# A change to a kernel

A Trainium2 kernel in raw Bass for eight cores. Each change is traced through the code before it is run; then its result is given, and at the end why.

## The inputs

From the reference program:

~~~python
kernel_name = 'mk_decoder_postln_d2_seqx_r8_97d042'
~~~

The reference program's inputs, by name, type and shape, before any split over the cores:

~~~text
x: float32 [32, 100, 256]
ctx_512: float32 [32, 1444, 64]
L0_attn_Wq: float32 [256, 256]
L0_attn_bq: float32 [256]
L0_attn_Wk: float32 [256, 256]
L0_attn_bk: float32 [256]
L0_attn_Wv: float32 [256, 256]
L0_attn_bv: float32 [256]
L0_attn_Wo: float32 [256, 256]
L0_attn_bo: float32 [256]
L0_xattn_Wq: float32 [256, 256]
L0_xattn_Wkv_expand: float32 [512, 64]
L0_xattn_Wout: float32 [256, 256]
L0_ffn_W1: float32 [1024, 256]
L0_ffn_W2: float32 [256, 1024]
L1_attn_w_norm: float32 [256]
L1_attn_w_qkv: float32 [384, 256]
L1_attn_w_out: float32 [256, 256]
L1_xattn_Wq: float32 [2048, 256]
L1_xattn_w_kc_q: float32 [16, 128, 192]
L1_xattn_w_kc_kv: float32 [16, 128, 64]
L1_xattn_W_qr: float32 [16, 192, 64]
L1_xattn_W_kr: float32 [16, 64, 64]
L1_xattn_Wo: float32 [256, 2048]
L1_ffn_w_gate: float32 [1024, 256]
L1_ffn_w_up: float32 [1024, 256]
L1_ffn_w_down: float32 [256, 1024]
~~~

## The kernel

This version passes the check below. Parts that the changes do not touch are left out, as marked.

~~~python
from contextlib import ExitStack
import numpy as np
import concourse.bass as bass
from concourse import mybir
F32 = mybir.dt.float32
F16 = mybir.dt.float16
BF16 = mybir.dt.bfloat16
ALU = mybir.AluOpType
ACT = mybir.ActivationFunctionType
AX = mybir.AxisListType
P = 128
CORES = 8
BY_BATCH = ("x", "ctx_512")
SLOTS = 4
HALF = SLOTS // 2
D = 256
DC = D // P
FF = 1024
FC = FF // P
LAT = 64
H0, HD0 = 16, 16
H1, KV1, HD1 = 32, 8, 8
HX, KX, QX, RX = 16, 128, 192, 64
QH = QX // 2
NKEY = 1444
NCH = 12
KP = -(-NKEY // NCH)
LASTK = NKEY - (KP - 1) * NCH
EPS = 1e-5
MAGIC = 12582912.0
QMAX, QMIN = 32767.0, -32768.0
ACT_SCALE = 0.1
PART1 = 4 * HD1
NEG = -1.0e30
HPB = 4
VROWS = P // HPB
SUM_ROW = HD0
NPIECE = 3
UH = 4
UNITS = HX // UH
PAIRS = NCH // 2
CPIECE = NCH // NPIECE
FRONT = (["xT0", "qk0", "v0", "kv_x0", "out_a0", "ln1", "xT1", "q_x0"]
# ... lines 44 to 48 left out
LAG = 1
LONG_LAG = 3
GROW = "hid_a"
SHRINK = "quant_xT"
STARTS = [t for t, stage in enumerate(FRONT) if not isinstance(stage, tuple) or stage[2] == "turn" or stage[1:] == (0, "scores")]
GROUPS = [FRONT[lo:hi] for lo, hi in zip(STARTS, STARTS[1:] + [len(FRONT)])]
def group_of(stage):
    return next(g for g, group in enumerate(GROUPS) if stage in group)
def lag_of(g):
    grown = max(0, g - group_of(GROW) + 1)
    shrunk = max(0, g - group_of(SHRINK) + 1)
    return max(LAG, min(LONG_LAG, LAG + grown) - shrunk)
def front_order():
    taken = 0
    for g in range(len(GROUPS)):
        for stage in GROUPS[g]:
            for j in range(HALF):
                yield stage, j
        while taken < g + 1 - lag_of(g):
            for stage in GROUPS[taken]:
                for j in range(HALF, SLOTS):
                    yield stage, j
            taken += 1
LATE = [stage for group in GROUPS[len(GROUPS) - LAG:] for stage in group]
def chunk_keys(c):
    return KP if c < LASTK else KP - 1
def chunk_at(c):
    return c * KP if c < LASTK else LASTK * KP + (c - LASTK) * (KP - 1)
def shape_constants(T):
    ident = np.eye(P, dtype=np.float32)
    causal = np.where(np.tril(np.ones((T, T), bool)), 0.0, NEG).astype(np.float32)
    def heads_of_rows(width):
        return (np.arange(P)[:, None] // width == np.arange(P // width)[None, :]).astype(np.float32)
    def picked(hd):
        picks = np.zeros((P, HPB, hd + 1), np.float32)
        for h in range(HPB):
            for d in range(hd):
                picks[h * VROWS + d, h, d] = 1.0
            picks[h * VROWS + SUM_ROW, h, hd] = 1.0
        return picks
# ... lines 89 to 91 left out
    cos1 = np.tile(np.concatenate([c, c], 1), (1, H1 + KV1)).astype(np.float32)
    sin1 = np.tile(np.concatenate([-s, s], 1), (1, H1 + KV1)).astype(np.float32)
# ... lines 94 to 101 left out
def decoder_kernel(nc, a):
    B, T, _ = a["x"].shape
    assert B == SLOTS and T <= P and HPB * T <= 512
    UQ = UH * T
    HU = UQ // 2
    with ExitStack() as ctx:
        def sb(name, shape, dt=F32):
            return ctx.enter_context(nc.sbuf_tensor(name, shape, dt))
        sems = {}
        def sem(name):
            if name not in sems:
                sems[name] = ctx.enter_context(nc.semaphore(name))
            return sems[name]
        ident = sb("ident_sb", [P, P])
        ident_b = sb("ident_b", [P, P], BF16)
        ident_h = sb("ident_h", [P, P], F16)
        ident_m = sb("ident_m", [P, P], F16)
        ones = sb("ones", [P, P])
# ... lines 120 to 142 left out
        NQKV = (H1 + 2 * KV1) * HD1
# ... lines 144 to 149 left out
        def per_slot(name, shape, dt=F32):
            return [sb(f"{name}{j}", shape, dt) for j in range(SLOTS)]
# ... lines 152 to 167 left out
        score_room = sb("scores", [P, SLOTS, HPB * T])
        scores = [score_room[0:T, j].rearrange("t (h k) -> t h k", h=HPB) for j in range(SLOTS)]
# ... lines 170 to 187 left out
        normed = attn
# ... lines 189 to 197 left out
        q_odd = [sb(f"q_odd{i}", [P, HU], F16) for i in range(2)]
        pmax = sb("pmax", [T, UH, NPIECE])
        umax = sb("umax", [T, UH], F16)
        prob_ring = sb("prob_ring", [P, 4, 2, UQ])
# ... lines 202 to 214 left out
        def part(rows, *shape):
            n = int(np.prod(shape))
            at = used[0]
            used[0] += n
            views = [r[0:rows, at:at + n] for r in room]
            if len(shape) == 2:
                views = [w.rearrange("p (a b) -> p a b", a=shape[0]) for w in views]
            return views
# ... lines 223 to 229 left out
        qrkr = part(QH, 2, LAT)
        cqk = part(KX, LAT)
        psum = ctx.enter_context(nc.psum_tensor("psum", [P, 8, 512], F32))
        SCORE = (0, 1)
        ACC = 2
        WORK = (3, 4, 5, 6, 7)
        LATE_BANKS = (5, 6, 7)
        front_bank = [psum[:, b, :] for b in (0, 5, 6, 7)]
        PVC = HPB * T
        def group_keys(j):
            return rot[j][:, H1 * HD1:].rearrange("t (g d) -> t g d", g=KV1).unsqueeze(2)\
                .broadcast_to([T, KV1, H1 // KV1, HD1])
# ... lines 242 to 256 left out
        ROTATE_AT = [FRONT[FRONT.index(first) + n] for first in (("x0", H0 // HPB - 1, "turn"), ("a1", 0, "turn"))
                     for n in range(4)]
        ROTATE_STEPS = range(6, 30, 3)
        ROUND_AT = "hid_b"
        PREP_FROM = "ln3"
        PREP_TO = "out_a1"
        PREP_SLOTS = (1, 3)
        prep_points = [(stage, j) for stage, j in front_order() if j in PREP_SLOTS
                       and FRONT.index(PREP_FROM) <= FRONT.index(stage) < FRONT.index(PREP_TO)]
        PREPARE = {prep_points[n * len(prep_points) // (3 * HX)]: n for n in range(3 * HX)}
        assert len(PREPARE) == 3 * HX
        def half_sem(name, j):
            return sem(f"{name}_{'ab'[j // HALF]}")
        def need(eng, name, j, r=0, R=1):
            eng.wait_ge(sem(name), j * R + r + 1)
        step_count = {"vector_step": 0, "pool_step": 0}
        def after_step(eng, name):
            step_count[name] += 1
            eng.wait_ge(sem(name), step_count[name])
        def need_round(eng, name, j, r, R):
            eng.wait_ge(half_sem(name, j), r * HALF + j % HALF + 1)
        EARLY_KEYS = {(("a1", 2 * n, "values"), SLOTS - 1): n for n in range(NPIECE)}
        EARLY_BANKS = (2, 4)
        def early_bank(n):
            return psum[:, EARLY_BANKS[n % len(EARLY_BANKS)], :]
        NORMS = ("ln1", "ln2", "ln3", "ln4")
        XNORMS = ("ln5", "final")
        def need_nth(eng, name, j, tag, tags):
            if tags is XNORMS:
                eng.wait_ge(sem(name), norm_order.index((tag, j, 0)) + 1)
            else:
                eng.wait_ge(half_sem(name, j), tags.index(tag) * HALF + j % HALF + 1)
        def norm_sem(name, j):
            return sem(name) if name.startswith("xnorm") else half_sem(name, j)
        NU = SLOTS * UNITS
        NPAIR = NU * PAIRS
        SUM_OPS = PAIRS
        def added(g):
            U, p = divmod(g, PAIRS)
            return U * SUM_OPS + max(p, 1)
        EARLY_HEADS = HX // 2 // UNITS * (UNITS - 1)
        MAX_AT = (0, 4, 6, 8, 10, UH * NPIECE, UH * NPIECE)
        def maxima_of(U, lo, hi):
            return [("max", U, k) for k in range(lo, hi)]
        FFN = [("gate", 0), ("up", 0), ("gate", 1), ("up", 1)]
        def between(U, p):
            uses = []
            j, u = divmod(U, UNITS)
            if p == 1 and U >= 1:
                uses.append([("sums", U - 1, 0)])
            if U + 1 < NU:
                uses += [maxima_of(U + 1, k, k + 2) for k in range(MAX_AT[p], MAX_AT[p + 1], 2)]
            if p == 3 and u == 0 and j > 0:
                uses.append([("out", j - 1, 0)])
            if u == 1 and j > 0 and p == 0:
                uses.append([("flip", j - 1, 0)])
            if u == 1 and 0 < j < SLOTS - 1 and 0 < p <= len(FFN):
                uses.append([(FFN[p - 1][0], j - 1, FFN[p - 1][1])])
            if u == 2 and 0 < j < SLOTS - 1 and p == 1:
                uses.append([("down", j - 1, 0)])
            if u == UNITS - 2 and 1 <= p <= NPIECE and 0 < j < SLOTS - 1:
                uses.append([("keys", j + 1, p - 1)])
            if p == 0 and u == UNITS - 2 and j + 1 < SLOTS:
                uses.append([("turn", j + 1, 0)])
            return uses
        def unit_items(g):
            U, p = divmod(g, PAIRS)
            j, u = divmod(U, UNITS)
            uses = between(U, p)
            chunks = [("chunk", n, 0) for n in (2 * g + 2, 2 * g + 3) if n < NU * NCH]
            late = [("out_begin", j, 0)] if g == NPAIR - 2 else []
            if g in ROTATE_STEPS:
                late.append(("rotate", 0, HALF * 4 + ROTATE_STEPS.index(g)))
            everything = [use for group in uses for use in group]
            if p == 0:
                items = chunks + [("pair", g, 0)] + everything + late
            elif p < PAIRS - 1:
                first, second, rest = uses[0] if uses else [], uses[1] if len(uses) > 1 else [], \
                    [use for group in uses[2:] for use in group]
                items = chunks[:1] + first + chunks[1:] + second + [("pair", g, 0)] + rest + late
            else:
                items = [("row", U + 1, 0)] if U + 1 < NU else []
                items += [("pair", g, 0), ("context", U, 0)] + chunks + everything
                items += [("query", U + 2, 0)] if U + 2 < NU else []
                items += late
            if j > 0 and (u, p) in NORM_AT and (j < SLOTS - 1 or u == 0):
                items.append((NORM_AT[u, p], j - 1, 0))
            return items
        NORM_AT = {(0, 3): "ln5", (0, 4): "ln5_end", (2, 1): "final", (2, 3): "final_end"}
        def opening():
            late = [("front", j, stage) for stage in LATE for j in range(HALF, SLOTS)]
            ends = [("front_end", j, 0) for j in range(SLOTS)]
            return ends[:1] + [("turn", 0, 0), ("ones", 1, 0)] + late + [("query", 0, 0)] + ends[1:] \
                + maxima_of(0, 0, UH * NPIECE) + [("row", 0, 0), ("query", 1, 0)] \
                + [("keys", 1, n) for n in range(NPIECE)] + [("chunk", 0, 0), ("chunk", 1, 0)]
        def tail():
            i, j = SLOTS - 2, SLOTS - 1
            return [("sums", NU - 1, 0), ("gate", i, 0), ("up", i, 0), ("out", j, 0), ("ln5", j, 0), ("gate", i, 1),
                    ("up", i, 1), ("ln5_end", j, 0), ("flip", j, 0), ("down", i, 0), ("gate", j, 0), ("final", i, 0),
                    ("up", j, 0), ("final_end", i, 0), ("gate", j, 1), ("up", j, 1), ("down", j, 0), ("final", j, 0),
                    ("final_end", j, 0)]
        ITEMS = opening() + [x for g in range(NPAIR) for x in unit_items(g)] + tail()
        norm_order = [item for item in ITEMS if item[0] in XNORMS]
        USES = ("keys", "query", "max", "row", "sums", "out", "flip", "gate", "up", "down", "turn")
        numbers = {x: n for n, x in enumerate(x for x in ITEMS if x[0] in USES and x[:2] != ("turn", 0))}
        switch = ITEMS.index(("front_end", SLOTS - 1, 0))
        before, last_in, bank_of = {}, {}, {}
        held = None
        for at, item in enumerate(ITEMS):
            if item in numbers and item not in bank_of or item[0] == "out_begin":
                free = [b for b in WORK if b != held and (at > switch or b not in LATE_BANKS)]
                b = min(free, key=lambda b: (last_in.get(b, -1), b))
                if item[0] == "out_begin":
                    item, held = ("out",) + item[1:], b
                before[item], bank_of[item], last_in[b] = last_in.get(b), b, numbers[item]
            elif item in bank_of:
                held = None
        def work_bank(item):
            return psum[:, bank_of[item], :]
        @block.sync
        def _(sp):
# ... lines 378 to 380 left out
            def load(pairs, name):
                for dst, src in pairs:
                    sp.dma_start(dst[:], src).then_inc(sem(name), 16)
# ... lines 384 to 387 left out
            def load_head(h):
                i = h % 2
                if h >= 2:
                    sp.wait_ge(sem("head_weights_used"), h - 1)
                for dst, src in ((w128_h[i], a["head_w128"][h]), (w96_h[i], a["head_w96"][h]), (w64_h[i], a["head_w64"][h])):
                    sp.dma_start(dst, src).then_inc(sem(f"head_weights{i}"), 16)
# ... lines 394 to 405 left out
                load_head(h)
            for j in (HALF - 1, SLOTS - 1):
                need(sp, "out_f0", j)
            for dst, src in late_loads:
                sp.dma_start(dst, src).then_inc(sem("late_weights"), 16)
            for j in range(SLOTS):
                need(sp, "final", j)
                sp.dma_start(a["out"][j], y[j][:]).then_inc(sem("stored"), 16)
            sp.wait_ge(sem("stored"), 16 * B)
        @block.tensor
        def _(pe):
            def mm(out, lhsT, rhs, start=True, stop=True):
                return nc.tensor.matmul(out, lhsT, rhs, start=start, stop=stop)
            pe.wait_ge(sem("constants_set"), 1)
            pe.wait_ge(sem("x_in"), 48)
            def prepare_head(n):
                h, third = divmod(n, 3)
                i = h % 2
                at = h % 2 * LAT
                if third == 0:
                    pe.wait_ge(sem(f"head_weights{i}"), 16 * 3 * (h // 2 + 1))
                    if h >= 1:
                        pe.wait_ge(sem("head_stored"), h)
                    for c in range(2):
                        last = mm(psum[0:QH, 1, c * LAT:(c + 1) * LAT], qrT_h[i][:, c * QH:(c + 1) * QH], krT_h[i])
                    last.then_inc(sem("qrkr"), 1)
                elif third == 1:
                    mm(psum[at:at + LAT, 3, 0:D], kckv_h[i], woT_h[i])
                    pe.wait_ge(sem("qrkr_sb"), h + 1)
                    for c in range(2):
                        last = mm(psum[0:KX, 1, 2 * LAT:3 * LAT], kcqT_h[i][:, c, :], qrkr[i][:, c, :], c == 0, c == 1)
                    last.then_inc(sem("cqk"), 1)
                else:
                    pe.wait_ge(sem("cqk_sb"), h + 1)
                    for c in range(DC):
                        last = mm(psum[:, 3, D + c * LAT:D + (c + 1) * LAT], wq_h[i][:, c * P:(c + 1) * P], cqk[i])
                    last.then_inc(sem("head_weights_used"), 1)
            def flip(out, src, dtype=F32):
                for c in range(DC):
                    last = nc.tensor.transpose(out[:, c * T:(c + 1) * T], src[:, c * P:(c + 1) * P],
                                               (ident if dtype == F32 else ident_b)[0:T, 0:T])
                return last
            def project(out, lhsT, rhs, chunks):
                for c in range(chunks):
                    last = mm(out, lhsT[:, c, :], rhs[:, c, :], c == 0, c == chunks - 1)
                return last
            def feature_major(out, w, src, cols):
                for n, m in enumerate(cols):
                    for c in range(DC):
                        last = mm(out[:, n * T:(n + 1) * T], w[:, c, m * P:(m + 1) * P], src[:, c, :],
                                  c == 0, c == DC - 1)
                return last
            def attention_round(j, stage):
                tag, r, half = stage
                heads, groups, hd, picks = (H0, H0, HD0, picks0) if tag == "x0" else (H1, KV1, HD1, picks1)
                R = heads // HPB
                bank = front_bank[j]
                if half == "scores":
                    if r == 0:
                        need(pe, "x0_qT" if tag == "x0" else "kT1_sb", j)
# ... lines 466 to 468 left out
                    need_round(pe, tag + "_kblock", j, r, R)
                    mm(bank[0:T, 0:HPB * T], ident_b[0:T, 0:T], mask[:], True, False)
                    if tag == "x0":
                        last = mm(bank[0:T, 0:HPB * T], qT[j][:, r // (P // HD0 // HPB), :],
                                  kblock[j][:, r % 2, :, :], False, True)
                    else:
                        last = mm(bank[0:T, 0:HPB * T], qpartsT[j][:, r, :], kblock1[j][:, r % 2, :, :], False, True)
                    last.then_inc(half_sem(tag + "_scores", j), 1)
                elif half == "values":
# ... lines 478 to 480 left out
                    for h in range(HPB):
                        last = mm(bank[h * VROWS:(h + 1) * VROWS, PVC:PVC + T], vaug[j][:, (r * HPB + h) * groups // heads, :],
                                  probsT[j][:, h, :])
                    last.then_inc(half_sem(tag + "_values", j), 1)
                else:
                    if half == "turn":
                        need_round(pe, tag + "_shifted", j, r, R)
                        for h in range(HPB):
                            last = nc.tensor.transpose(bank[0:T, h * T:(h + 1) * T], scores[j][:, h, :],
                                                       ident[0:T, 0:T])
                    if r > 0:
                        need_round(pe, tag + "_outT", j, r - 1, R)
                        last = mm(bank[0:T, PVC:PVC + HPB * (hd + 1)], outT[j], picks[:].rearrange("p h d -> p (h d)"))
                    last.then_inc(half_sem(tag + "_turned", j), 1)
            def front(j, stage):
# ... lines 496 to 498 left out
                elif stage == "xT0":
                    mm(bank[0:LAT, DC * T:(DC + 1) * T], ctx_head[:, j, :], ident[0:T, 0:T])
                    flip(bank, xf[j]).then_inc(sem("xT0"), 1)
                elif stage == "qk0":
# ... lines 503 to 509 left out
                elif stage == "kv_x0":
                    need(pe, "phi_v", j, 1, 2)
                    pe.wait_ge(sem("x0_weights"), 16 * len(x0_loads))
                    for m in range(DC):
                        mm(bank[:, m * T:(m + 1) * T], w_x0kv[:, m * P:(m + 1) * P], ctx_headT[j][:])
                    mm(bank[0:T, DC * T:DC * T + D], ctx_headT[j][:], w_x0kv[:, D:2 * D]).then_inc(sem("kv_x0"), 1)
                elif stage == "out_a0":
                    need(pe, "context0", j)
# ... lines 518 to 546 left out
                elif stage == "out_f0":
                    need(pe, "gelu", j)
                    project(bank[0:T, 0:D], hid[j], w_f0b, FC).then_inc(sem("out_f0"), 1)
                elif stage == "quant_xT":
                    need(pe, "quant_x", j)
                    flip(bank.bitcast(BF16), quant[j], BF16).then_inc(sem("quant_xT"), 1)
                elif stage == "qkv1":
                    need(pe, "quant_xT_sb", j)
                    project(bank[0:T, 0:NQKV], quantT[j], w_qkv_i, DC).then_inc(sem("qkv1"), 1)
                elif stage in ("qT1", "kT1"):
                    need(pe, "low1", j)
                    if stage == "kT1":
                        need(pe, "qT1_sb", j)
                    src = (qparts if stage == "qT1" else kparts)[j][:].rearrange("t h s d -> t (h s d)")
                    for r in range(H1 // HPB):
                        last = nc.tensor.transpose(bank.bitcast(F16)[:, r * T:(r + 1) * T],
                                                   src[:, r * P:(r + 1) * P], ident_h[0:T, 0:T])
                    last.then_inc(sem(stage), 1)
                elif stage == "quant_oT":
                    need(pe, "quant_o", j)
                    flip(bank.bitcast(BF16), quant[j], BF16).then_inc(sem("quant_oT"), 1)
                elif stage == "out_a1":
                    need(pe, "quant_oT_sb", j)
                    project(bank[0:T, 0:D], quantT[j], w_out_i, DC).then_inc(sem("out_a1"), 1)
            def project_heads(out, j, first, end):
                pe.wait_ge(sem("unit_out"), j * UNITS + end * UNITS // (HX // 2))
                for h in range(first, end):
                    last = mm(out[0:T, 0:D], ctxn[h // UH][:, h % UH * T:(h % UH + 1) * T], out_w[:, h, :],
                              h == 0, h == HX // 2 - 1)
                return last
            def turn_keys(out, j, k):
                for c in range(k * CPIECE, (k + 1) * CPIECE):
                    K, at = chunk_keys(c), chunk_at(c) - chunk_at(k * CPIECE)
                    last = nc.tensor.transpose(out[0:LAT, at:at + K], key[j][0:K, c, :], ident[0:K, 0:K])
                return last
            def early_keys(k):
                need(pe, "keys_rotated", 0)
                if k >= len(EARLY_BANKS):
                    pe.wait_ge(sem("early_low"), k - len(EARLY_BANKS) + 1)
                turn_keys(early_bank(k), 0, k).then_inc(sem("early_keys"), 1)
            def take(item):
                if before[item] is not None:
                    pe.wait_ge(sem("work_free"), before[item] + 1)
                elif bank_of[item] in LATE_BANKS:
                    need(pe, "ln4", SLOTS - 1)
                return work_bank(item)
            def score_chunk(n):
                U, c = divmod(n, NCH)
                j = U // UNITS
                if c == 0:
                    need(pe, "key_ones", j)
                    pe.wait_ge(sem("row_copied"), (U + 1))
                if n >= len(SCORE):
                    pe.wait_ge(sem("chunk_exp"), n - len(SCORE) + 1)
                K, at = chunk_keys(c), chunk_at(c)
                out = psum[0:K, SCORE[n % len(SCORE)], 0:UQ]
                mm(out, keyT_hi[j][:, at:at + K], q_hl[U % 2][:], True, False)
                mm(out, keyT_lo[j][:, at:at + K], q_hm[U % 2][:], False, True).then_inc(sem("chunk_scores"), 1)
            def value_pair(g):
                U, p = divmod(g, PAIRS)
                pe.wait_ge(sem("chunk_exp"), (2 * g + 2))
                if p == 0 and U >= 1:
                    pe.wait_ge(sem("context_copied"), U)
                for s in range(2):
                    c = 2 * p + s
                    K = chunk_keys(c)
                    for half in range(2):
                        last = mm(psum[half * LAT:(half + 1) * LAT, ACC, 0:HU], key[U // UNITS][0:K, c, :],
                                  prob[g % 4][0:K, s, half * HU:(half + 1) * HU], c == 0, c == NCH - 1)
                last.then_inc(sem("pairs_used"), 1)
            def walk(items):
                for item in items:
                    what, i, k = item
                    if item == ("out", SLOTS - 1, 0):
                        out = work_bank(item)
                    elif item in numbers:
                        out = take(item)
                    if what == "front":
                        front(i, k)
                    elif what == "out_begin":
                        project_heads(take(("out", i, 0)), i, 0, EARLY_HEADS)
                    elif what == "chunk":
                        score_chunk(i)
                    elif what == "pair":
                        value_pair(i)
                    elif what == "turn":
                        need(pe, "ln4", i)
                        if i == 0:
                            flip(front_bank[0], x[i]).then_inc(sem("xT4"), 1)
                        else:
                            flip(out, x[i]).then_inc(sem("work_ready"), 1)
                    elif what == "keys":
                        need(pe, "keys_rotated", i)
                        turn_keys(out, i, k).then_inc(sem("work_ready"), 1)
                    elif what == "query":
                        j, u = divmod(i, UNITS)
                        if u < 2:
                            need(pe, "xT4_sb", j)
                        for pair in range(UH // 2):
                            h = u * UH + 2 * pair
                            for c in range(DC):
                                last = mm(out[:, pair * T:(pair + 1) * T],
                                          score_w[:, c, h:h + 2, :].rearrange("p h l -> p (h l)"),
                                          xTx[j][:, c, :], c == 0, c == DC - 1)
                        last.then_inc(sem("work_ready"), 1)
                    elif what == "max":
                        j = i // UNITS
                        if k == 0:
                            pe.wait_ge(sem("q_high"), (i + 1))
                        pair, piece, odd = k // 2 // NPIECE, k // 2 % NPIECE, k % 2
                        lo, hi = chunk_at(piece * CPIECE), chunk_at((piece + 1) * CPIECE)
                        rows = slice(odd * LAT, (odd + 1) * LAT)
                        q = (q_odd if odd else q_hm)[i % 2][rows, pair * T:(pair + 1) * T]
                        mm(out[0:T, 0:hi - lo], q, keyT_hi[j][rows, lo:hi]).then_inc(sem("work_ready"), 1)
                    elif what == "row":
                        pe.wait_ge(sem("umax"), (i + 1))
                        for h in range(UH):
                            last = mm(out[LAT:LAT + 1, h * T:(h + 1) * T], umax[:, h:h + 1], ident_m[0:T, 0:T])
                        last.then_inc(sem("work_ready"), 1)
                    elif what == "sums":
                        if i < NU - 1:
                            pe.wait_ge(sem("prob_sum"), (i + 1) * SUM_OPS)
                            parts = [ptotal]
                        else:
                            pe.wait_ge(sem("prob_sum"), i * SUM_OPS + PAIRS - 2)
                            pe.wait_ge(sem("chunk_exp"), 2 * NPAIR)
                            parts = [psums[:, 0], psums[:, 1], prob[(NPAIR - 1) % 4][:, 0], prob[(NPAIR - 1) % 4][:, 1]]
                        for n, part_of in enumerate(parts):
                            K = KP if n < 2 else chunk_keys(NCH - 1)
                            for half in range(2):
                                last = mm(out[half * LAT:(half + 1) * LAT, 0:HU], ones[0:K, 0:LAT],
                                          part_of[0:K, half * HU:(half + 1) * HU], n == 0, n == len(parts) - 1)
                        last.then_inc(sem("work_ready"), 1)
# ... lines 680 to 686 left out
                        pe.wait_ge(sem("late_weights"), 16 * len(late_loads))
                        feature_major(out, w_f1g if what == "gate" else w_f1u, xTf, range(k * HPB, (k + 1) * HPB))\
                            .then_inc(sem("work_ready"), 1)
                    elif what == "down":
                        for c in range(FC):
                            if c % HPB == 0:
                                pe.wait_ge(sem("work_free"), numbers[("up", i, c // HPB)] + 1)
                            last = mm(out[0:T, 0:D], fhid[:, c // HPB, c % HPB * T:(c % HPB + 1) * T], w_f1d[:, c, :],
                                      c == 0, c == FC - 1)
                        last.then_inc(sem("work_ready"), 1)
            for stage, j in front_order():
                if (stage, j) == (ROUND_AT, 0):
                    pe.wait_ge(sem("wabs"), 1)
                    mm(psum[:, 3, 0:2], ones[:], wstat[:, 0:2]).then_inc(sem("wabs_sum"), 1)
                front(j, stage)
                if (stage, j) in PREPARE:
                    prepare_head(PREPARE[stage, j])
                if (stage, j) in EARLY_KEYS:
                    early_keys(EARLY_KEYS[stage, j])
            pe.wait_ge(sem("head_stored"), HX)
            walk(ITEMS)
        @block.scalar
        def _(act):
            def run(out, in_, func=ACT.Copy, **kw):
                return nc.scalar.activation(out, in_, func, **kw)
            def measure_weights():
                act.wait_ge(sem("a1_weights"), 16 * len(a1_loads))
                run(wtmp, w_qkv[:], ACT.Abs, accum_out=wstat[:, 0:1]).then_inc(sem("wabs_qkv"), 1)
                act.wait_ge(sem("wabs_qkv"), 1)
                run(wtmp[:, :, 0:D], w_out[:], ACT.Abs, accum_out=wstat[:, 1:2]).then_inc(sem("wabs"), 1)
            def prepare_head(n):
                h, third = divmod(n, 3)
                i = h % 2
                at = h % 2 * LAT
                if third == 0:
                    act.wait_ge(sem("qrkr"), h + 1)
                    run(qrkr[i].rearrange("p c d -> p (c d)"), psum[0:QH, 1, 0:2 * LAT]).then_inc(sem("qrkr_sb"), 1)
                elif third == 1:
                    act.wait_ge(sem("cqk"), h + 1)
                    run(cqk[i], psum[:, 1, 2 * LAT:3 * LAT]).then_inc(sem("cqk_sb"), 1)
                else:
                    if h == 0:
                        act.wait_ge(sem("wround"), 6)
                    act.wait_ge(sem("head_weights_used"), h + 1)
                    run(out_w[at:at + LAT, h // UH * 2 + h % UH // 2, :], psum[at:at + LAT, 3, 0:D])
                    run(score_w[:, :, h, :], psum[:, 3, D:D + DC * LAT].rearrange("p (c d) -> p c d", c=DC))\
                        .then_inc(sem("head_stored"), 1)
            def two(src):
                return src[:, 0:DC * T].rearrange("p (c t) -> p c t", c=DC)
            def front(j, stage):
                bank = front_bank[j]
                if isinstance(stage, tuple):
                    tag, r, half = stage
                    R, hd = (H0 // HPB, HD0) if tag == "x0" else (H1 // HPB, HD1)
                    if half == "values":
                        need_round(act, tag + "_values", j, r, R)
                        run(outT[j], bank[:, PVC:PVC + T]).then_inc(half_sem(tag + "_outT", j), 1)
                    elif half != "scores":
                        need_round(act, tag + "_turned", j, r, R + 1)
                        if half == "turn":
                            run(probsT[j][:], bank[0:T, 0:HPB * T].rearrange("p (h t) -> p h t", h=HPB), ACT.Exp,
                                scale=hd ** -0.5).then_inc(half_sem(tag + "_exp", j), 1)
# ... lines 749 to 780 left out
                elif stage == "normed":
                    need(act, "ln3", j)
                    run(normed[j][:], xf[j][:], ACT.Square, accum_out=stat[j][:, 10:11]).then_inc(sem("squares"), 1)
                elif stage in ("quant_xT", "quant_oT"):
                    need(act, stage, j)
# ... lines 786 to 798 left out
            def copy_keys(j, k, w):
                lo, hi = chunk_at(k * CPIECE), chunk_at((k + 1) * CPIECE)
                run(keyT_hi[j][0:LAT, lo:hi], w[0:LAT, 0:hi - lo])
                run(keyT_hi[j][LAT:P, lo:hi], w[0:LAT, 0:hi - lo]).then_inc(sem("key_again"), 1)
            def early_keys(k):
                need(act, "a1_v", 0)
                act.wait_ge(sem("early_keys"), k + 1)
                copy_keys(0, k, early_bank(k))
            def exp_chunk(n):
                g, s = divmod(n, 2)
                act.wait_ge(sem("chunk_scores"), (n + 1))
                if g >= 4:
                    act.wait_ge(sem("pairs_used"), (g - 3))
                    act.wait_ge(sem("prob_sum"), added(g - 4))
                K = chunk_keys(n % NCH)
                run(prob[g % 4][0:K, s, :], psum[0:K, SCORE[n % len(SCORE)], 0:UQ], ACT.Exp).then_inc(sem("chunk_exp"), 1)
            def walk(items):
                for item in items:
# ... lines 817 to 821 left out
                    elif what == "context":
                        act.wait_ge(sem("pairs_used"), (i + 1) * PAIRS)
                        u = i % UNITS
                        run(ctxn[u // 2][:, u % 2 * HU:(u % 2 + 1) * HU], psum[:, ACC, 0:HU]).then_inc(sem("context_copied"), 1)
                    elif item == ("turn", 0, 0):
                        act.wait_ge(sem("xT4"), 1)
                        run(xTx[0][:], two(front_bank[0])).then_inc(sem("xT4_sb"), 1)
                    elif what in ("turn", "keys", "query", "flip", "gate"):
# ... lines 830 to 835 left out
                        elif what == "query":
                            even, odd = w[0:LAT, 0:HU], w[LAT:P, 0:HU]
                            run(q_hm[i % 2][0:LAT, 0:HU], even)
                            run(q_odd[i % 2][LAT:P, :], odd).then_inc(sem("q_high"), 1)
                            run(q_hm[i % 2][0:LAT, HU:UQ], odd)
                            run(q_hl[i % 2][0:LAT, 0:HU], even)
                            run(q_hl[i % 2][0:LAT, HU:UQ], odd).then_inc(sem("q_again"), 1)
                        elif what == "flip":
                            run(xTf[:], two(w)).then_inc(sem("xT5_sb"), 1)
# ... lines 845 to 856 left out
        def _(dve):
            V = nc.vector
# ... lines 859 to 882 left out
            def variance(j, tag, tags, name, t, st):
                V.bn_stats(st[:, 0:6], t[:]).then_inc(sem("vector_step"), 1)
                after_step(dve, "vector_step")
                V.bn_aggr(st[:, 6:8], st[:, 0:6]).then_inc(norm_sem(name + "_var", j), 1)
            def normalise(j, tag, tags, name, out, t, st):
                need_nth(dve, name + "_rstd", j, tag, tags)
                V.tensor_scalar(out[:], t[:], st[:, 6:7], st[:, 9:10], ALU.subtract, ALU.mult).then_inc(sem(tag), 1)
            def residual(j, ready, tag):
                need(dve, ready, j)
                V.tensor_tensor(xf[j][:], front_bank[j][0:T, 0:D], xf[j][:], ALU.add).then_inc(sem("vector_step"), 1)
                after_step(dve, "vector_step")
                variance(j, tag, NORMS, "norm", xf[j], stat[j])
            def attention_round(j, stage):
                tag, r, half = stage
                heads, hd = (H0, HD0) if tag == "x0" else (H1, HD1)
                R = heads // HPB
# ... lines 899 to 935 left out
            def front(j, stage):
# ... lines 937 to 963 left out
                elif stage == "out_f0":
                    residual(j, "out_f0", "ln3")
                elif stage in ("ln1", "ln2", "ln3"):
                    normalise(j, stage, NORMS, "norm", xf[j], xf[j], stat[j])
                elif stage in ("hid_a", "hid_b"):
# ... lines 969 to 973 left out
                    if half:
# ... lines 975 to 978 left out
                        V.tensor_scalar(hid[j][:], hid[j][:], MAGIC, ACT_SCALE, ALU.subtract, ALU.mult)\
                            .then_inc(sem("grid"), 1)
                elif stage == "quant_x":
                    need(dve, "rms", j)
                    dve.wait_ge(sem("rotary"), 16 * len(rotary_loads))
                    scaled = V.scalar_tensor_tensor(out=normed[j][:], in0=xf[j][:], scalar=stat[j][:, 13:14],
                                                    in1=w_norm[:], op0=ALU.mult, op1=ALU.mult)
                    if j % HALF == HALF - 1:
                        scaled.then_inc(sem("vector_step"), 1)
                        after_step(dve, "vector_step")
                        quantise((j - 1, j), normed, 6, "quant_x")
                elif stage == "qkv1":
                    need(dve, "qkv1", j)
                    V.tensor_scalar(qkv[j][:], bank[0:T, 0:NQKV], stat[j][:, 11:12], None, ALU.mult)\
                        .then_inc(sem("qkv1_sb"), 1)
                elif stage == "rope":
                    need(dve, "rot_sin", j)
                    n = (H1 + KV1) * HD1
                    V.tensor_tensor(qkv[j][:, 0:n], qkv[j][:, 0:n], cos1[:], ALU.mult).then_inc(sem("vector_step"), 1)
                    after_step(dve, "vector_step")
                    V.tensor_tensor(rot[j][:], rot[j][:], qkv[j][:, 0:n], ALU.add).then_inc(sem("rotated"), 1)
                elif stage == "low1":
                    need(dve, "high1", j)
                    q = rot[j][:, 0:H1 * HD1].rearrange("t (h d) -> t h d", d=HD1)
                    V.tensor_tensor(qparts[j][:, :, 1, :], q, qparts[j][:, :, 0, :], ALU.subtract)
                    V.tensor_tensor(kparts[j][:, :, 2, :].rearrange("t (g r) d -> t g r d", g=KV1), group_keys(j),
                                    kparts[j][:, :, 0, :].rearrange("t (g r) d -> t g r d", g=KV1), ALU.subtract)\
                        .then_inc(sem("low1"), 1)
                elif stage == "kT1":
                    need(dve, "kT1", j)
                    V.tensor_copy(kpartsT[j][:], bank.bitcast(F16)[:, 0:H1 // HPB * T].rearrange("p (r t) -> p r t", t=T))\
                        .then_inc(sem("kT1_sb"), 1)
                elif stage == "quant_o":
                    if j % HALF == HALF - 1:
                        need_round(dve, "a1_attn", j, H1 // HPB - 1, H1 // HPB)
                        quantise((j - 1, j), attn, 7, "quant_o")
                elif stage == "out_a1":
                    need(dve, "out_a1", j)
                    V.scalar_tensor_tensor(out=xf[j][:], in0=bank[0:T, 0:D], scalar=stat[j][:, 11:12],
                                           in1=xf[j][:], op0=ALU.mult, op1=ALU.add).then_inc(sem("vector_step"), 1)
                    after_step(dve, "vector_step")
                    variance(j, "ln4", NORMS, "norm", xf[j], stat[j])
            def ones_row(j):
                V.memset(keyT_lo[j][LAT:LAT + 1, :], 1.0).then_inc(sem("key_ones"), 1)
            def lower_keys(j, k, w):
                dve.wait_ge(sem("key_again"), j * NPIECE + k + 1)
                lo, hi = chunk_at(k * CPIECE), chunk_at((k + 1) * CPIECE)
                return V.tensor_tensor(keyT_lo[j][0:LAT, lo:hi], w[0:LAT, 0:hi - lo], keyT_hi[j][0:LAT, lo:hi],
                                       ALU.subtract)
            def walk(items):
                def after(item):
                    dve.wait_ge(sem("work_free"), numbers[item] + 1)
                for item in items:
                    what, i, k = item
                    if item in numbers:
                        w = work_bank(item)
                        if what in ("gate", "turn", "flip"):
                            dve.wait_ge(sem("work_free"), numbers[item])
                        else:
                            dve.wait_ge(sem("work_ready"), numbers[item] + 1)
                    if what == "front":
                        front(i, k)
                    elif what == "ones":
                        ones_row(i)
                    elif what == "front_end":
                        normalise(i, "ln4", NORMS, "norm", x[i], xf[i], stat[i])
                    elif what == "turn" and i > 0:
                        need(dve, "xT4_sb", i)
                        dve.sem_inc(sem("work_free"), 1)
                    elif what == "flip":
                        need(dve, "xT5_sb", i)
                        dve.sem_inc(sem("work_free"), 1)
                    elif what == "gate":
                        need(dve, "tanh", i, k, 2)
                        V.scalar_tensor_tensor(out=fhid[:, k, :], in0=fhid[:, k, :], scalar=1.0, in1=w[:, 0:HPB * T],
                                               op0=ALU.add, op1=ALU.mult).then_inc(sem("work_free"), 1)
                    elif what == "up":
                        dve.wait_ge(sem("work_free"), numbers[("gate", i, k)] + 1)
                        V.scalar_tensor_tensor(out=fhid[:, k, :], in0=w[:, 0:HPB * T], scalar=0.5, in1=fhid[:, k, :],
                                               op0=ALU.mult, op1=ALU.mult)\
                            .then_inc(sem("work_free"), 1)
                    elif what == "down":
                        V.tensor_tensor(y[i][:], w[0:T, 0:D], y[i][:], ALU.add).then_inc(sem("work_free"), 1)
                        after(item)
                    elif what == "keys":
                        if k == 0 and i > 1:
                            ones_row(i)
                        lower_keys(i, k, w).then_inc(sem("work_free"), 1)
                    elif what == "query":
                        dve.wait_ge(sem("q_again"), (i + 1))
                        V.tensor_tensor(q_hl[i % 2][LAT:P, 0:HU], w[0:LAT, 0:HU], q_hm[i % 2][0:LAT, 0:HU], ALU.subtract)
                        V.tensor_tensor(q_hl[i % 2][LAT:P, HU:UQ], w[LAT:P, 0:HU], q_odd[i % 2][LAT:P, :], ALU.subtract)\
                            .then_inc(sem("work_free"), 1)
                    elif what == "max":
                        pair, piece, odd = k // 2 // NPIECE, k // 2 % NPIECE, k % 2
                        h, p = odd * (UH // 2) + pair, piece
                        if k == 0 and i > 0:
                            dve.wait_ge(sem("umax"), i)
                        V.tensor_reduce(pmax[:, h, p:p + 1],
                                        w[0:T, 0:chunk_at((p + 1) * CPIECE) - chunk_at(p * CPIECE)],
                                        AX.X, ALU.max).then_inc(sem("work_free"), 1)
                        if k == UH * NPIECE - 1:
                            after(item)
                            V.tensor_reduce(umax[:], pmax[:], AX.X, ALU.max).then_inc(sem("umax"), 1)
                    elif what == "row":
                        V.tensor_copy(q_hm[i % 2][LAT:LAT + 1, :], w[LAT:LAT + 1, 0:UQ]).then_inc(sem("work_free"), 1)
                        after(item)
                        dve.sem_inc(sem("row_copied"), 1)
                    elif what == "sums":
# ... lines 1088 to 1091 left out
                        dve.wait_ge(sem("context_copied"), (i + 1))
                        u = i % UNITS
                        c = ctxn[u // 2][:, u % 2 * HU:(u % 2 + 1) * HU]
                        V.tensor_tensor(c, c, drec[:], ALU.mult).then_inc(sem("unit_out"), 1)
# ... lines 1096 to 1106 left out
            for stage, j in front_order():
# ... lines 1108 to 1113 left out
                if (stage, j) == ("hid_a", SLOTS - 1):
                    ones_row(0)
            walk(ITEMS)
        @block.gpsimd
        def _(pool):
            G = nc.gpsimd
            G.memset(ones[:], 1.0)
            G.memset(mhalf[:], -0.5)
            G.memset(eps[:], EPS)
# ... lines 1123 to 1129 left out
            def root(j, tag, tags, name, st):
                need_nth(pool, name + "_var", j, tag, tags)
                G.tensor_tensor(st[:, 8:9], st[:, 7:8], eps[0:T, :], ALU.add).then_inc(sem("pool_step"), 1)
                after_step(pool, "pool_step")
                G.tensor_tensor(st[:, 9:10], st[:, 8:9], mhalf[0:T, :], ALU.pow).then_inc(norm_sem(name + "_rstd", j), 1)
            def block_keys(j, tag, r):
                heads, rows, blocks, keysT = (H0, rows0, kblock, kT0) if tag == "x0" else (H1, rows1, kblock1, kpartsT)
                per = rows.shape[1] // HPB
                if r >= 2:
                    need_round(pool, tag + "_scores", j, r - 2, heads // HPB)
                at = r % per * HPB
                G.tensor_tensor(blocks[j][:, r % 2, :, :],
                                keysT[j][:, r // per:r // per + 1, :].broadcast_to([P, HPB, T]),
                                rows[:, at:at + HPB].unsqueeze(2).broadcast_to([P, HPB, T]), ALU.mult)\
                    .then_inc(half_sem(tag + "_kblock", j), 1)
            def front(j, stage):
                if isinstance(stage, tuple):
                    tag, r, half = stage
                    if half == "scores" and r + 1 < (H0 if tag == "x0" else H1) // HPB:
                        block_keys(j, tag, r + 1)
                elif stage == "kv_x0":
                    need(pool, "kT0", j)
                    block_keys(j, "x0", 0)
                elif stage in ("out_a0", "out_x0", "out_f0", "out_a1"):
                    tag = {"out_a0": "ln1", "out_x0": "ln2", "out_f0": "ln3", "out_a1": "ln4"}[stage]
                    root(j, tag, NORMS, "norm", stat[j])
                elif stage == "normed":
                    need(pool, "squares", j)
                    G.tensor_tensor(stat[j][:, 12:13], stat[j][:, 10:11], per_d[0:T, :], ALU.mult)\
                        .then_inc(sem("pool_step"), 1)
                    after_step(pool, "pool_step")
                    G.tensor_tensor(stat[j][:, 14:15], stat[j][:, 12:13], eps[0:T, :], ALU.add)\
                        .then_inc(sem("pool_step"), 1)
                    after_step(pool, "pool_step")
                    G.tensor_tensor(stat[j][:, 13:14], stat[j][:, 14:15], mhalf[0:T, :], ALU.pow)\
                        .then_inc(sem("rms"), 1)
                elif stage == "qkv1":
                    need(pool, "qkv1_sb", j)
                    n = (H1 + KV1) * HD1
                    q3 = qkv[j][:, 0:n].rearrange("t (h d) -> t h d", d=HD1)
                    r3 = rot[j][:].rearrange("t (h d) -> t h d", d=HD1)
                    s3 = sin1[:].rearrange("t (h d) -> t h d", d=HD1)
                    half = HD1 // 2
                    G.tensor_tensor(r3[:, :, 0:half], q3[:, :, half:HD1], s3[:, :, 0:half], ALU.mult)
                    G.tensor_tensor(r3[:, :, half:HD1], q3[:, :, 0:half], s3[:, :, half:HD1], ALU.mult)\
                        .then_inc(sem("rot_sin"), 1)
                    G.tensor_copy(vaug[j][:, 0:KV1, 0:HD1], qkv[j][:, n:].rearrange("t (g d) -> t g d", g=KV1))\
                        .then_inc(sem("a1_v"), 1)
                elif stage == "kT1":
                    need(pool, "kT1_sb", j)
                    block_keys(j, "a1", 0)
# ... lines 1181 to 1199 left out
            def add_probabilities(g):
# ... lines 1201 to 1206 left out
                K = chunk_keys(2 * p)
# ... lines 1208 to 1216 left out
            def walk(items):
                for item in items:
                    what, i, k = item
                    if what == "front":
                        front(i, k)
                    elif what == "rotate":
                        rotate_keys(*pieces[k])
                    elif what == "pair":
                        add_probabilities(i)
                    elif what in ("ln5", "final"):
                        root(i, what, XNORMS, "xnorm", xstat[i])
# ... lines 1228 to 1233 left out
def kernel(**inputs):
# ... lines 1235 to 1237 left out
    T = v["x"].shape[1]
# ... lines 1239 to 1256 left out
    for name, arr in v.items():
# ... lines 1258 to 1261 left out
        args[name] = nc.dram_tensor(f"in_{name}", shape, mybir.dt.from_np(arr.dtype), kind="ExternalInput").ap()
    per_core = v["x"].shape[0] // CORES
    args["out"] = nc.dram_tensor("out_x", (per_core,) + v["x"].shape[1:], F32, kind="ExternalOutput").ap()
# ... lines 1265 to 1270 left out
~~~

## The check

Each version is built for the chip and then run in the instruction-level simulator with its race detector on. The run must end, and the outputs must be finite and agree with the reference within bounds. A version can fail by a data race, a semaphore race, a deadlock, NaN or inf, wrong values, a read of memory that it has not written, or a refusal by the build. The simulator fills memory that was never written with NaN and refuses most reads of bytes that still belong to an earlier tile.

## Change 1, to the kernel above

~~~diff
--- before.py
+++ after.py
@@ -275,8 +275,11 @@
             eng.wait_ge(sem(name), step_count[name])
         def need_round(eng, name, j, r, R):
             eng.wait_ge(half_sem(name, j), r * HALF + j % HALF + 1)
+        FILL = {"ln3": 1, "normed": 2, "quant_x": 3, "quant_xT": 1, "qkv1": 1, "rope": 2, "low1": 2, "qT1": 1, "kT1": 1,
+                "kT1_pause": 3, ("a1", 0, "scores"): 2, ("a1", 1, "scores"): 2, "quant_o": 3, "out_a1": 2}
+        FILL_TURN, FILL_QUERY, FILL_MAX, FILL_ROW, FILL_CHUNK = 4, 4, 2, 4, 4
         EARLY_KEYS = {(("a1", 2 * n, "values"), SLOTS - 1): n for n in range(NPIECE)}
-        EARLY_BANKS = (2, 4)
+        EARLY_BANKS = (4,)
         def early_bank(n):
             return psum[:, EARLY_BANKS[n % len(EARLY_BANKS)], :]
         NORMS = ("ln1", "ln2", "ln3", "ln4")
@@ -314,7 +317,7 @@
                 uses.append([(FFN[p - 1][0], j - 1, FFN[p - 1][1])])
             if u == 2 and 0 < j < SLOTS - 1 and p == 1:
                 uses.append([("down", j - 1, 0)])
-            if u == UNITS - 2 and 1 <= p <= NPIECE and 0 < j < SLOTS - 1:
+            if u == UNITS - 2 and 1 <= p <= NPIECE and j < SLOTS - 1:
                 uses.append([("keys", j + 1, p - 1)])
             if p == 0 and u == UNITS - 2 and j + 1 < SLOTS:
                 uses.append([("turn", j + 1, 0)])
@@ -346,9 +349,9 @@
         def opening():
             late = [("front", j, stage) for stage in LATE for j in range(HALF, SLOTS)]
             ends = [("front_end", j, 0) for j in range(SLOTS)]
-            return ends[:1] + [("turn", 0, 0), ("ones", 1, 0)] + late + [("query", 0, 0)] + ends[1:] \
+            return ends[:1] + [("turn", 0, 0)] + late + [("query", 0, 0)] + ends[1:] \
                 + maxima_of(0, 0, UH * NPIECE) + [("row", 0, 0), ("query", 1, 0)] \
-                + [("keys", 1, n) for n in range(NPIECE)] + [("chunk", 0, 0), ("chunk", 1, 0)]
+                + [("chunk", 0, 0), ("chunk", 1, 0)]
         def tail():
             i, j = SLOTS - 2, SLOTS - 1
             return [("sums", NU - 1, 0), ("gate", i, 0), ("up", i, 0), ("out", j, 0), ("ln5", j, 0), ("gate", i, 1),
@@ -418,6 +421,10 @@
                 return nc.tensor.matmul(out, lhsT, rhs, start=start, stop=stop)
             pe.wait_ge(sem("constants_set"), 1)
             pe.wait_ge(sem("x_in"), 48)
+            filler = ones[:].bitcast(BF16)
+            def fill(n):
+                for _ in range(2 * n):
+                    mm(psum[:, ACC, 0:2 * P], ident_b[:], filler)
             def prepare_head(n):
                 h, third = divmod(n, 3)
                 i = h % 2
@@ -621,8 +628,13 @@
                         out = work_bank(item)
                     elif item in numbers:
                         out = take(item)
+                    if what == "row" and i == 0:
+                        fill(FILL_ROW)
+                    if what == "chunk" and i == 0:
+                        fill(FILL_CHUNK)
                     if what == "front":
                         front(i, k)
+                        fill(FILL.get(k, 0))
                     elif what == "out_begin":
                         project_heads(take(("out", i, 0)), i, 0, EARLY_HEADS)
                     elif what == "chunk":
@@ -633,6 +645,7 @@
                         need(pe, "ln4", i)
                         if i == 0:
                             flip(front_bank[0], x[i]).then_inc(sem("xT4"), 1)
+                            fill(FILL_TURN)
                         else:
                             flip(out, x[i]).then_inc(sem("work_ready"), 1)
                     elif what == "keys":
@@ -649,6 +662,8 @@
                                           score_w[:, c, h:h + 2, :].rearrange("p h l -> p (h l)"),
                                           xTx[j][:, c, :], c == 0, c == DC - 1)
                         last.then_inc(sem("work_ready"), 1)
+                        if i == 0:
+                            fill(FILL_QUERY)
                     elif what == "max":
                         j = i // UNITS
                         if k == 0:
@@ -658,6 +673,8 @@
                         rows = slice(odd * LAT, (odd + 1) * LAT)
                         q = (q_odd if odd else q_hm)[i % 2][rows, pair * T:(pair + 1) * T]
                         mm(out[0:T, 0:hi - lo], q, keyT_hi[j][rows, lo:hi]).then_inc(sem("work_ready"), 1)
+                        if i == 0 and odd:
+                            fill(FILL_MAX)
                     elif what == "row":
                         pe.wait_ge(sem("umax"), (i + 1))
                         for h in range(UH):
@@ -699,6 +716,7 @@
                     pe.wait_ge(sem("wabs"), 1)
                     mm(psum[:, 3, 0:2], ones[:], wstat[:, 0:2]).then_inc(sem("wabs_sum"), 1)
                 front(j, stage)
+                fill(FILL.get(stage, 0))
                 if (stage, j) in PREPARE:
                     prepare_head(PREPARE[stage, j])
                 if (stage, j) in EARLY_KEYS:
@@ -1038,8 +1056,6 @@
                             dve.wait_ge(sem("work_ready"), numbers[item] + 1)
                     if what == "front":
                         front(i, k)
-                    elif what == "ones":
-                        ones_row(i)
                     elif what == "front_end":
                         normalise(i, "ln4", NORMS, "norm", x[i], xf[i], stat[i])
                     elif what == "turn" and i > 0:
@@ -1061,7 +1077,7 @@
                         V.tensor_tensor(y[i][:], w[0:T, 0:D], y[i][:], ALU.add).then_inc(sem("work_free"), 1)
                         after(item)
                     elif what == "keys":
-                        if k == 0 and i > 1:
+                        if k == 0:
                             ones_row(i)
                         lower_keys(i, k, w).then_inc(sem("work_free"), 1)
                     elif what == "query":
~~~

### Trace

**1. Hunks in order.**
- `FILL` and the `FILL_*` constants are new Python tables. `EARLY_BANKS` goes from `(2, 4)` to `(4,)`.
- `between`: `0 < j < SLOTS - 1` becomes `j < SLOTS - 1`, so keys(1, 0..2) land in U=2, p=1..3.
- `opening` loses `("ones", 1, 0)` and keys(1, *).
- PE gains `filler`, a bf16 view of `ones`, and `fill(n)`, which issues 2n matmuls into `psum[:, ACC, 0:256]` (bank 2).
- Fill calls are added around row 0, chunk 0, fronts, turn 0, query 0, the odd maxima of unit 0, and in the front loop.
- DVE loses the "ones" branch. The keys branch runs `ones_row(i)` for every i at k == 0.

**2. Operands of `fill`.** `ones` is [128,128] fp32, so the bf16 view is [128,256]. This matches the `bank.bitcast(BF16)` use, where columns double. The stationary operand `ident_b` is [128,128] BF16. The output is 128 partitions by 256 fp32, or 1024 bytes, inside one 2 KiB bank. Each fp32 1.0 (0x3f800000) reads as bf16 0 and 1.0, both finite. The operands are legal for the engine.

Are both written before the first fill? PE starts with `pe.wait_ge(sem("constants_set"), 1)`. The first stage with a FILL entry is ln3, which follows `mm(psum[:, 3, 0:2], ones[:], ...)` at `hid_b`, and that matmul reads all of `ones`. `ident_b` has been read as `[0:T, 0:T]` by the x0 rounds. The lines that write all 128 rows of `ident_b` are left out. The tile is declared [P, P], and no printed line limits its writer to T rows.

**3. Bank 2 while fills run.** Who else touches bank 2? `front_bank` is banks 0, 5, 6, 7. `prepare_head` uses 1 and 3, WORK is 3 to 7, and SCORE is 0 and 1. Early keys used bank 2 before and now use only bank 4. The printed lines leave `value_pair` (PE) and the ACT "context" copy, which waits `pairs_used >= (i + 1) * PAIRS`.

Does a fill come after pair 0? The calls in `walk` are limited to i == 0 items and fronts. Turn 0, query 0, max 0, row 0, chunk 0 and the fronts all sit in `opening()`, while the first pair comes from `unit_items(0)`. So every fill precedes value_pair(0) on PE. The Trainium skill's PSUM page says that matmuls start and complete in program order, so these writes are ordered. No printed instruction reads what a fill wrote.

**4. Accumulation bits in bank 2.** Fills start with `start=True` and set bits on columns 0..255 of all quadrants. value_pair opens each half with `c == 0` as start. Half 0 is partitions 0-63 and half 1 is 64-127, so they occupy different quadrants. Each start clears its own bits and overwrites. No fill falls inside a bank 2 group, so the sums do not contain filler.

**5. One early bank.** `early_bank(n)` is now bank 4 for n = 0, 1, 2. PE: k=0 has no wait, k=1 waits `early_low >= 1`, and k=2 waits `early_low >= 2`. Before, only k=2 waited, for 1. The write of piece k therefore follows DVE's reading of piece k-1. ACT's read is covered too, because `lower_keys` first waits `key_again >= k + 1`, which is the second copy's increment. A piece is 4*121 = 484 columns, within 512.

Can this stall? PE stops at ("a1",2,"values"), slot 3, until DVE has lowered piece 0. Piece 0 needs PE's early_keys(0), two rounds before, and `a1_v` of slot 0. The DVE lines that issue the early lowering (1108-1113) and the ACT loop lines are left out. `EARLY_KEYS` is defined for all engines, and its points are two rounds apart. At those points the PE work that piece 0 depends on is all earlier. No cycle is shown.

**6. Bank 4 handed to work items.** query(0) precedes `switch`, so free is [3, 4] and it gets bank 3. max(0,0) gets bank 4 with `before` None, so `take` issues no wait. Does its write race with DVE's read of early piece 2?

max(0,0) waits `q_high >= 1`. ACT gives that after `work_ready` of query 0. query 0 needs `xT4_sb`, which needs `xT4`, whose flip needs `ln4` of slot 0. DVE increments `ln4` in front_end 0, in `walk(ITEMS)`, after the whole front loop. The skill's PSUM page describes the VectorE queue as strict FIFO. Before the change, bank 4's last reader was piece 1; now it is piece 2, still in that front loop. ACT's read is before DVE's through `key_again`. The chain closes this.

Banks 5 to 7 wait for `ln4` of slot 3. Bank 3 is clear because of `pe.wait_ge(sem("head_stored"), HX)`.

**7. keys(1) later.** U=2 has j=0, u=2. p=1 yields sums(1), max(3,4..5), keys(1,0); p=2 and p=3 yield further maxima and keys(1,1), keys(1,2). Each key item appears once, so `numbers`, `bank_of` and `before` stay consistent across engines, because all walk one `ITEMS`.

Readers: max(4, ...) starts at U=3, p=0. It waits `q_high >= 5`, and query(4) is at U=2, p=5, after ACT's key copies at p=1..3. Chunk 48 is issued at g=23, waiting `key_ones >= 2` and `row_copied >= 5`. DVE reaches that row after lower_keys(1, 2), so `keyT_lo[1]` is complete.

`key_again` counts run 1..3 early, 4..6 for slot 1, 7..9 for slot 2, in ACT's item order. `keys_rotated` for slot 1: steps 6, 9, ..., 27 take pieces from `HALF * 4` = 8 on, which leaves the first eight to the front loop. The body of `rotate_keys` is left out, and its order is unchanged.

**8. Ones rows.** `key_ones` increments are slot 0 at `hid_a`, then slots 1, 2, 3 at their keys k=0. `need(pe, "key_ones", j)` is j+1 and the increments come in that order from one engine. The memset row is 64 and `lower_keys` writes rows 0..63, so they do not overlap. The moved write is later than before and earlier than its first reader.

**9. Chunk 0 without keys before it.** Bank 0 was last read by ACT's turn(0) copy, closed by query(0)'s `xT4_sb` wait. Bank 1 was last read by `prepare_head`, closed by `head_stored`. `q_hl[0]` and `keyT_lo[0]` are closed by `row_copied >= 1`: DVE writes the row after its query 0 item, which waited `q_again`. Removing keys(1) took no wait that chunk 0 needs.

**10. Deadlock in the moved keys.** PE at keys(1) waits on a bank freed by earlier DVE items. ACT and DVE then follow the same list. U=6 already has the same pattern, with FFN work besides. Following U=2 step by step, keys(1,0) depends only on items earlier in the list, so no backward wait appears.

**11. Weighing.** No fault follows from the printed lines. The riskiest access is max(0,0)'s write to bank 4 without a bank wait, now after early piece 2. `need(pe, "ln4", i)` behind turn 0 closes it. The residue is the unseen writer of `ident_b` and the unseen placement of early lowering. The forecast is a pass.

Verdict before the run: it passes the check (chance of passing: 87 in 100).

### Result

The version passed the check. It also gave the right result on a Trainium2 chip.

## Why change 1 passed

A near version failed with a data race:

~~~text
PsumBankConflict: PSUM bank conflict (core 0): Activation READ(psum) and the earlier PE WRITE(psum) both use PSUM bank 1, partitions 0-31, and nothing orders them: the earlier instruction is PE instruction #387 and engine Activation is only synchronized with PE instructions through #379.
Prior Instruction I-712 :  PE Matmult out=[dt.float32@psum_set+768:[[4096, 128], [1, 256]]] in=[dt.bfloat16@ones_set:[[256, 128], [1, 256]], dt.bfloat16@ident_b_set:[[128, 128], [1, 128]]] start_tensor_calc=True stop_tensor_calc=True tile_size=(128, 128) tile_position=(0, 0) 
[cut]
~~~

From that version to this one:

~~~diff
--- before.py
+++ after.py
@@ -280,5 +280,5 @@
         FILL_TURN, FILL_QUERY, FILL_MAX, FILL_ROW, FILL_CHUNK = 4, 4, 2, 4, 4
         EARLY_KEYS = {(("a1", 2 * n, "values"), SLOTS - 1): n for n in range(NPIECE)}
-        EARLY_BANKS = (2, 4)
+        EARLY_BANKS = (4,)
         def early_bank(n):
             return psum[:, EARLY_BANKS[n % len(EARLY_BANKS)], :]
@@ -425,5 +425,5 @@
             def fill(n):
                 for _ in range(2 * n):
-                    mm(psum[:, 1, 2 * P:4 * P], ident_b[:], filler)
+                    mm(psum[:, ACC, 0:2 * P], ident_b[:], filler)
             def prepare_head(n):
                 h, third = divmod(n, 3)
~~~

The filler needs a PSUM bank that no other engine reads while it runs. `fill` contains no wait, so only waits that PE already makes elsewhere can order it after another engine's earlier access to a shared bank.

In the near version it wrote `psum[:, 1, 2 * P:4 * P]`; `@psum_set+768` is 512 + 256, bank 1 from column 256. `prepare_head` uses that bank's columns 0 to 191: PE increments `qrkr` or `cqk`, and ACT then copies from bank 1. PE can meet a later stage's fill before it waits for that copy. The message names the fill (inputs `ones_set`, `ident_b_set`) as the unordered write, instruction #387 against synchronization through #379. The ACT instruction's line is cut off; of the printed ACT reads of bank 1 only these copies fit, because `exp_chunk` waits for scores that PE issues after every fill. Disjoint columns do not help: the skill's PSUM page states, and the message applies, that engines collide by bank and quadrant.

Here `mm(psum[:, ACC, 0:2 * P], ident_b[:], filler)` uses bank 2, and `EARLY_BANKS = (4,)` removes the key pieces that ACT and DVE read there. Moving only the fill would leave early key pieces 0 and 2 in bank 2, where ACT and DVE read them and no wait in `fill` orders a later fill after those reads (not run). Of bank 2's remaining printed users, `value_pair` comes after every fill in PE order, and ACT's "context" copy waits for `pairs_used`, which `value_pair` increments.

The trace in hindsight. Step 3 decided it, by listing bank 2's users and placing every fill before pair 0. Step 5 covered the other half, the early keys reduced to one bank.

One false number, step 5: "A piece is 4*121 = 484 columns". With `LASTK` = 1444 - 120*12 = 4, only piece 0 has 484; pieces 1 and 2 have 4*120 = 480. All stay within 512. In the same step "k=0 has no wait" holds only for the bank: `early_keys` first waits for `keys_rotated` at every k.

Step 2 (writer of `ident_b`, place of ln3 in `FRONT`), steps 5 and 6 (place of the early lowering) and step 7 (`rotate_keys`, the keys copy) rested on left-out lines. The pass settles those doubts for the simulator, and the correct chip result agrees.

To carry over. When dummy matmuls are added to a raw kernel without waits, list every other engine's access to the bank they write, whatever its columns, over the whole span in which they issue; if tiles were moved out to free that bank, recheck the reuse waits of the bank that took them.
